# A change to a kernel

A Trainium2 kernel in raw Bass. Each change is traced through the code before it is run; then its result is given, and at the end why.

## The inputs

From the reference program:

~~~python
kernel_name = 'mk_gnn_preln_d4_gnn_r32_c1ab6c'
~~~

The reference program's inputs, by name, type and shape:

~~~text
x: float32 [3125, 128]
src: int32 [103125]
dst: int32 [103125]
edge_type_8: int32 [103125]
L0_gnn_W_root: float32 [128, 128]
L0_gnn_W_rel: float32 [128, 128]
L0_gnn_b_rel: float32 [128]
L0_gnn_gamma: float32 [128]
L0_gnn_beta: float32 [128]
L1_gnn_W_self0: float32 [128, 128]
L1_gnn_W_neigh0: float32 [128, 128]
L1_gnn_b0: float32 [128]
L1_gnn_W_self1: float32 [128, 128]
L1_gnn_W_neigh1: float32 [128, 128]
L1_gnn_b1: float32 [128]
L2_gnn_W_src: float32 [128, 128]
L2_gnn_b_src: float32 [128]
L2_gnn_W_dst: float32 [128, 128]
L2_gnn_b_dst: float32 [128]
L2_gnn_att: float32 [8, 16]
L2_gnn_bias_out: float32 [128]
L2_gnn_ln_gamma: float32 [128]
L2_gnn_ln_beta: float32 [128]
L3_gnn_w1: float32 [8, 128, 128]
L3_gnn_sl1: float32 [128, 128]
L3_gnn_b1: float32 [128]
L3_gnn_w2: float32 [8, 128, 128]
L3_gnn_sl2: float32 [128, 128]
L3_gnn_b2: float32 [128]
~~~

## The kernel

This version passes the check below. Parts that the changes do not touch are left out, as marked.

~~~python
from contextlib import ExitStack
import concourse.bass as bass
from concourse import mybir
F32 = mybir.dt.float32
I32 = mybir.dt.int32
F16 = mybir.dt.float16
B16 = mybir.dt.bfloat16
ALU = mybir.AluOpType
ACT = mybir.ActivationFunctionType
AX = mybir.AxisListType
ENG = mybir.EngineType
P = 128
N = 3125
E = 103125
NT = -(-N // P)
NP = NT * P
LAST = N - (NT - 1) * P
ET = -(-E // P)
U = 13
IT = ET // U
PARTS = ((0, 3), (3, 6), (6, 9), (9, 11), (11, U))
W = 4096 + P
PAIRS = 33
PW = PAIRS * P
PIECES = 2 * ET
PT = U
RING = 3
SEG = 4 * P
R = 8
HEADS = 8
HD = P // HEADS
RW = P + HEADS
NCH = 8
CH = NP // NCH
EPS = 1e-5
BIG = 1e30
STRIDE = 512 - P
BANKS = 8
LASTFIRST = NP - P
HI = NT
WD = 4
CELLS = HI * WD
KT = 7
STEPS_OF = 19
SLOTS = STEPS_OF + 1
EPOCHS = 84
STEPS = EPOCHS * STEPS_OF
QUARTER = STEPS // 4
GROUP = 4
WINDOWS = EPOCHS // GROUP
SPANNED = GROUP * STEPS_OF + 1
CHUNK = 112
CHUNKS = 7
DST = CHUNK * WD
BLOCKS = CHUNK * CHUNKS
assert EPOCHS % GROUP == 0 and STEPS % 4 == 0 and STEPS >= ET + BLOCKS - 1 and KT * P >= BLOCKS
assert BLOCKS * WD >= N and SLOTS % 4 == 0 and SLOTS // 4 * CELLS <= 512
assert PIECES <= PT * P and N + ET + P - 1 <= PW and ET % U == 0 and ET * P >= E and CH * 4 <= 2048
class Lane:
    def __init__(self, eng, sem):
        self.eng, self.sem, self.n = eng, sem, 0
    def after(self, *marks):
        if self.n:
            self.eng.wait_ge(self.sem, self.n)
        for sem, n in marks:
            self.eng.wait_ge(sem, n)
        return self.eng
    def need(self, *marks):
        for sem, n in marks:
            self.eng.wait_ge(sem, n)
        return self.eng
    def did(self, ins):
        ins.then_inc(self.sem, 1)
        self.n += 1
        return (self.sem, self.n)
    def now(self):
        return (self.sem, self.n)
class Dma:
    def __init__(self, sem):
        self.sem, self.n = sem, 0
    def did(self, ins):
        ins.then_inc(self.sem, 16)
        self.n += 16
        return (self.sem, self.n)
    def now(self):
        return (self.sem, self.n)
def build(nc, a, out):
    with ExitStack() as ctx:
        def sem(name):
            return ctx.enter_context(nc.semaphore(name))
        def sb(name, shape, dt=F32):
            return ctx.enter_context(nc.sbuf_tensor(name, shape, dt))
        V = Lane(nc.vector, sem("s_dve"))
        A = Lane(nc.scalar, sem("s_act"))
        T = Lane(nc.tensor, sem("s_pe"))
        G = Lane(nc.gpsimd, sem("s_pool"))
# ... lines 97 to 100 left out
        START = 16
# ... lines 102 to 106 left out
        X = sb("X", [P, NT, P])
        H = sb("H", [P, NT, P])
        trio = sb("trio", [P, 3 * NP])
        HT = trio[:, 0:NP]
# ... lines 111 to 146 left out
        sums = ctx.enter_context(nc.psum_tensor("sums", [P, BANKS * 512], F32))
        pb = [sums[:, i * 512:(i + 1) * 512] for i in range(BANKS)]
        bank = sums[:, :].rearrange("p (j c) -> p j c", c=512)
        def dram(name, shape, dt=F32):
            return nc.dram_tensor(name, shape, dt, kind="Internal").ap()
        adj = dram("adj", [P, (KT * P + SPANNED) * CELLS])
        xs_t, xd_t = dram("xs_t", [NP, RW]), dram("xd_t", [W, RW])
        rel_t = dram("rel_t", [R * NP, P])
# ... lines 155 to 169 left out
        def tmp(stack, name, shape, dt=F32):
            return stack.enter_context(nc.sbuf_tensor(name, shape, dt))
        los = tmp(dense, "edge_lo", [P, EPOCHS, STEPS_OF], F16)
        cells = tmp(dense, "edge_cell", [P, EPOCHS, STEPS_OF], F16)
        iota_lo = tmp(dense, "iota_lo", [P, P, STEPS_OF], F16)
        iota_cell = tmp(dense, "iota_cell", [P, CELLS], F16)
        steprow = tmp(dense, "steprow", [1, EPOCHS, 32], I32)
        dstf = invdeg[:, 4 * P:(4 + KT) * P].rearrange("p (k e) -> p k e", e=P)
# ... lines 178 to 193 left out
        iota_s = tmp(early, "iota_s", [P, STEPS])
        iota_ci = tmp(early, "iota_ci", [P, CELLS], I32)
        pid_i = tmp(early, "pid_i", [P, KT], I32)
        pid = tmp(early, "pid", [P, KT])
# ... lines 198 to 240 left out
        io = G.did(G.after().iota(iota_i[:, :], pattern=[[1, P]], base=0, channel_multiplier=0))
        cio = G.did(G.after().iota(iota_ci[:, :], pattern=[[1, CELLS]], base=1, channel_multiplier=0))
        G.did(G.after().memset(ident[:, :], 0.0))
        idn = G.did(G.after().affine_select(out=ident[:, :], in_=ident[:, :], compare_op=ALU.not_equal, fill=1.0,
# ... lines 245 to 258 left out
        G.did(G.after().tensor_scalar(twice, twice, 1.0, 1.0, ALU.min, ALU.add))
        relled = G.did(G.after().tensor_tensor(relf, dstf[:, :, :],
                                               dstf[:, :, 0:1].to_broadcast([P, KT, P]), ALU.subtract))
        s_seg = Dma(sem("s_segments"))
        nc.sync.wait_ge(*relled)
        s_seg.did(nc.sync.dma_start(rel_tile.rearrange("(k p) e -> p k e", p=P), relf))
        s_seg.did(nc.sync.dma_start(seg_tile[:, 3 * P:SEG].rearrange("(k p) s -> p k s", p=P), twice))
# ... lines 266 to 278 left out
        V.did(V.after().scalar_tensor_tensor(out=starts[:, :], in0=starts[:, :], scalar=float(ET - 1), in1=pid[:, :],
                                             op0=ALU.min, op1=ALU.add))
# ... lines 281 to 289 left out
        def quarters(t):
            return t.rearrange("p (j c) -> p j c", c=QUARTER)
# ... lines 292 to 295 left out
        V.did(V.after().scalar_tensor_tensor(out=digits[:, 0], in0=hi_i[:, 0], scalar=-float(P), in1=srow[:, :, :],
                                             op0=ALU.mult, op1=ALU.add))
# ... lines 298 to 329 left out
        V.did(V.after().tensor_tensor(jr, bs0, b0[:, :].unsqueeze(2).to_broadcast([1, EPOCHS, STEPS_OF]), ALU.subtract))
        V.did(V.after().tensor_scalar(step, jr, float(SLOTS // 4), None, ALU.is_ge))
        for q in (2, 3):
            V.did(V.after().scalar_tensor_tensor(out=step, in0=jr, scalar=float(q * SLOTS // 4), in1=step,
                                                 op0=ALU.is_ge, op1=ALU.add))
        V.did(V.after().tensor_scalar(jr, jr, float(CELLS), None, ALU.mult))
        V.did(V.after().scalar_tensor_tensor(out=step, in0=step, scalar=float(512 - SLOTS // 4 * CELLS), in1=jr,
                                             op0=ALU.mult, op1=ALU.add))
        b0w = b0[:, :].rearrange("p (w g) -> p w g", g=GROUP)
        V.did(V.after().tensor_scalar(b0[:, :], b0[:, :], float(CELLS), None, ALU.mult))
        V.did(V.after().tensor_copy(windowrow[:, :], b0w[:, :, 0]))
        V.did(V.after().tensor_tensor(epochrow[0:1, :, 0:GROUP], b0w,
# ... lines 342 to 347 left out
        V.did(V.after(dsts).scalar_tensor_tensor(out=quarters(rels), in0=quarters(bs[:, :]), scalar=-float(WD),
                                                 in1=bank[:, 4:8, 0:QUARTER], op0=ALU.mult, op1=ALU.add))
        V.did(V.after().tensor_scalar(inside, rels, 0.0, None, ALU.is_ge))
        V.did(V.after().scalar_tensor_tensor(out=inside, in0=rels, scalar=float(WD), in1=inside,
                                             op0=ALU.is_lt, op1=ALU.mult))
        V.did(V.after(looked).scalar_tensor_tensor(out=quarters(rels), in0=bank[:, 0:4, 0:QUARTER], scalar=float(WD),
                                                   in1=quarters(rels), op0=ALU.mult, op1=ALU.add))
        celled = V.did(V.after().scalar_tensor_tensor(out=cells[:, :, :].rearrange("p e k -> p (e k)"), in0=rels,
                                                      scalar=1.0, in1=inside, op0=ALU.add, op1=ALU.mult))
        T.need(idn, s_par.now(), celled)
        for j, n in enumerate(raw):
            tw = T.did(nc.tensor.transpose(pb[4][:, j * P:(j + 1) * P], wraw[n], ident[:, :]))
        A.need(tw)
        for j, n in enumerate(raw):
            A.did(nc.scalar.activation(Wt[n][:, :], pb[4][:, j * P:(j + 1) * P], ACT.Copy))
        wt_ready = A.now()
        last_evac = {b: wt_ready for b in (4, 5, 6, 7)}
        rot = [0]
        def groups(per_bank=4):
            for g in range(0, NT, per_bank):
                b = 4 + rot[0] % 4
                rot[0] += 1
                yield b, list(range(g, min(g + per_bank, NT)))
        def turn(src_tiles, evac, *marks):
            T.need(*marks)
            for b, tiles in groups():
                T.need(last_evac[b])
                for j, t in enumerate(tiles):
                    m = T.did(nc.tensor.transpose(pb[b][:, j * P:(j + 1) * P], src_tiles(t), ident[:, :]))
                last_evac[b] = evac(pb[b][:, 0:len(tiles) * P], tiles, m)
        def product(terms, evac, *marks, per_bank=4, width=P):
            T.need(*marks)
            for b, tiles in groups(per_bank):
                T.need(last_evac[b])
                w = width
                for j, t in enumerate(tiles):
                    for n, (lhs, rhs) in enumerate(terms):
                        m = nc.tensor.matmul(pb[b][:, j * w:(j + 1) * w], lhs[:, t * P:(t + 1) * P], rhs,
                                             start=(n == 0), stop=(n == len(terms) - 1))
                    m = T.did(m)
                last_evac[b] = evac(pb[b][:, 0:len(tiles) * w], tiles, m)
        def tiles_of(arr, tiles):
            return arr[:, tiles[0]:tiles[-1] + 1, :].rearrange("p t d -> p (t d)")
        def cols_of(arr, tiles):
            return arr[:, tiles[0] * P:(tiles[-1] + 1) * P]
        def to(dst, view, func=ACT.Copy):
            def evac(ps, tiles, m):
                A.need(m)
                return A.did(nc.scalar.activation(view(dst, tiles), ps, func))
            return evac
        def add_to_x(ps, tiles, m):
            V.after(m)
            xv = tiles_of(X, tiles)
            return V.did(nc.vector.tensor_tensor(xv, xv, ps, ALU.add))
        def plus_row(dst, row, then=None):
            def evac(ps, tiles, m):
                V.after(m)
                w = row.shape[1]
                rb = row[:, :].unsqueeze(1).to_broadcast([P, len(tiles), w])
                m = V.did(nc.vector.tensor_tensor(dst[:, tiles[0]:tiles[-1] + 1, :],
                                                  ps.rearrange("p (t d) -> p t d", d=w), rb, ALU.add))
                return then(tiles, m) if then else m
            return evac
        def plus_own(ps, tiles, m):
            V.after(m)
            m = V.did(nc.vector.tensor_tensor(tiles_of(H, tiles), ps, tiles_of(B1, tiles), ALU.add))
            A.did(A.after(m).activation(tiles_of(H, tiles), tiles_of(H, tiles), ACT.Relu))
            return m
        def tile_moments(src, tiles):
            V.after()
            for t in tiles:
                m = V.did(nc.vector.bn_stats(halves_of[:, t, :], src[:, t, :]))
            return m
        def join_moments(lo, hi):
            (me, se), (mo, so) = ((halves_of[:, lo:hi, j], halves_of[:, lo:hi, j + 1]) for j in (1, 4))
            twice_mean, diff, var = (st[n][:, lo:hi] for n in ("sum", "diff", "var"))
            V.did(V.after().tensor_tensor(diff, me, mo, ALU.subtract))
            V.did(nc.vector.tensor_tensor(var, se, so, ALU.add))
            V.did(nc.vector.tensor_tensor(twice_mean, me, mo, ALU.add))
            V.did(V.after().scalar_tensor_tensor(out=diff, in0=diff, scalar=P / 4.0, in1=diff, op0=ALU.mult, op1=ALU.mult))
            V.did(V.after().tensor_tensor(var, var, diff, ALU.add))
            m = V.did(V.after().tensor_scalar(var, var, 1.0 / P, EPS, ALU.mult, ALU.add))
            m = A.did(A.after(m).activation(st["sd"][:, lo:hi], var, ACT.Sqrt))
            V.did(V.after(m).reciprocal(st["rstd"][:, lo:hi], st["sd"][:, lo:hi]))
            return V.did(V.after().scalar_tensor_tensor(out=st["shift"][:, lo:hi], in0=twice_mean, scalar=-0.5,
                                                        in1=st["rstd"][:, lo:hi], op0=ALU.mult, op1=ALU.mult))
        def relu_tiles(tiles):
            for t in tiles:
                m = A.did(nc.scalar.activation(H[:, t, :], X[:, t, :], ACT.Relu, bias=st["shift"][:, t:t + 1],
                                               scale=st["rstd"][:, t:t + 1]))
            return m
        def turn_tiles(tiles, m, on_vector=True):
            b = 4 + rot[0] % 4
            rot[0] += 1
            T.need(m, last_evac[b])
            for j, t in enumerate(tiles):
                m = T.did(nc.tensor.transpose(pb[b][:, j * P:(j + 1) * P], H[:, t, :], ident[:, :]))
            if on_vector:
                V.need(m)
                last_evac[b] = V.did(nc.vector.tensor_copy(cols_of(HT, tiles), pb[b][:, 0:len(tiles) * P]))
            else:
                A.need(m)
                last_evac[b] = A.did(nc.scalar.activation(cols_of(HT, tiles), pb[b][:, 0:len(tiles) * P], ACT.Copy))
            return last_evac[b]
        def relu_and_turn(lo, hi, joined):
            A.need(joined)
            for g in range(lo, hi, 4):
                tiles = list(range(g, min(g + 4, hi)))
                m = turn_tiles(tiles, relu_tiles(tiles))
            return m
        s_tab = Dma(sem("s_tab"))
        def slot(t):
            return (rows if t % (2 * U) < U else win)[:, t % U, :]
        def slot_sem(t):
            return (s_row if t % (2 * U) < U else s_odd)[t % U]
        def round_hots(i):
            return (hot, pbc)[i % 2]
        def zeros_into_banks(start, stop):
            for j in range(BANKS):
                w = 1 if stop else 512
                m = nc.tensor.matmul(pb[j][:, 0:w], zeros[:, 0:P], zeros[:, 0:w], start=start, stop=stop)
            return T.did(m)
        def clear_banks():
            T.need(A.now(), V.now())
            return zeros_into_banks(start=True, stop=False)
        def sum_in_banks(table, index, ready):
            hots0, summed0 = cnt[hots_n], cnt[summed_n]
            got0 = {s: cnt[s] for s in (*s_row, *s_odd)}
            def gather_rows_of_tiles():
                nc.gpsimd.wait_ge(*tabled)
                nc.gpsimd.wait_ge(*ready)
                for t in range(ET):
                    nc.gpsimd.wait_ge(summed_n, summed0 + max(0, t - 2 * U + 1))
                    nc.gpsimd.indirect_dma_start(
                        slot(t), None, table[:, :],
                        bass.IndirectOffsetOnAxis(ap=index[:, t:t + 1], axis=0)).then_inc(slot_sem(t), 16)
            def compare_rounds():
                nc.vector.wait_ge(summed_n, summed0)
                for i in range(IT):
                    if i > 1:
                        nc.vector.wait_ge(summed_n, summed0 + (i - 1) * U)
                    for k in range(U):
                        t = i * U + k
                        made = nc.vector.tensor_scalar(round_hots(i)[:, k, :], iota[:, :], rel[:, t:t + 1], None,
                                                       ALU.is_equal)
                    made.then_inc(hots_n, 1)
            def places(i):
                return nc.values_load_multi_w_load_instructions(
                    offrow[0:1, i, 0:U], engines=(ENG.PE,), min_val=0, max_val=BANKS * 512 - P,
                    skip_runtime_bounds_check_because="clamped on the chip")[1]
            def add_tiles():
                nc.tensor.wait_ge(*placed)
                place = places(0)
                for i in range(IT):
                    nc.tensor.wait_ge(hots_n, hots0 + i + 1)
                    for k in range(U):
                        t = i * U + k
                        nc.tensor.wait_ge(slot_sem(t), got0[slot_sem(t)] + 16 * (t // (2 * U) + 1))
                        nc.tensor.matmul(sums[:, bass.ds(place[k], P)], slot(t), round_hots(i)[:, k, :],
                                         start=False, stop=False).then_inc(summed_n, 1)
                    if i < IT - 1:
                        place = places(i + 1)
            gather_rows_of_tiles()
            compare_rounds()
            add_tiles()
            closed = zeros_into_banks(start=False, stop=True)
            cnt[hots_n] += IT
            cnt[summed_n] += ET
            for s in (*s_row, *s_odd):
                cnt[s] += 16 * (IT // 2)
            return closed
        def own_into_banks(w):
            clear_banks()
            for j in range(BANKS):
                lo = j * STRIDE
                n = STRIDE if j < BANKS - 1 else 512
                nc.tensor.matmul(pb[j][:, 0:n], Wt[w][:, :], HT[:, lo:lo + n], start=False, stop=False)
        def fold_bank(j, dst, relu=False, **bias):
            lo, end = j * STRIDE, STRIDE if j < BANKS - 1 else 512
            plain = ACT.Identity if bias else ACT.Copy
            head = dst[:, lo:lo + P]
            A.did(nc.scalar.activation(head, pb[j][:, 0:P], ACT.Relu if relu and j == 0 else plain, **bias))
            m = A.did(nc.scalar.activation(dst[:, lo + P:lo + end], pb[j][:, P:end], ACT.Relu if relu else plain, **bias))
            if j:
                m = V.did(V.after(m).tensor_tensor(head, head, pb[j - 1][:, STRIDE:512], ALU.add))
                if relu:
                    m = V.did(V.after().tensor_scalar(head, head, 0.0, None, ALU.max))
            return m
        def tiles_of_bank(j):
            return list(range(3 * j, 3 * j + 3 if j < BANKS - 1 else NT))
        def turn_bank(j, src, folded, add):
            T.need(folded[j], folded[min(j + 1, BANKS - 1)])
            tiles = tiles_of_bank(j)
            for i, t in enumerate(tiles):
                m = T.did(nc.tensor.transpose(pb[j][:, i * P:(i + 1) * P], src[:, t * P:(t + 1) * P], ident[:, :]))
            last_evac[j] = add(pb[j][:, 0:len(tiles) * P], tiles, m)
            return tiles
        early.close()
        build = ExitStack()
        filled = [tmp(build, f"adj_window{j}", [P, SPANNED * CELLS]) for j in (0, 1)]
        hot_lo = [tmp(build, f"hot_lo{j}", [P, P, STEPS_OF], F16) for j in (0, 1)]
        hot_cell = [tmp(build, f"hot_cell{j}", [P, STEPS_OF, CELLS], F16) for j in (0, 1)]
        G.need(V.now(), T.now(), A.now())
        wiped = [G.did(nc.gpsimd.memset(filled[j][:, :], 0.0)) for j in (0, 1)]
        ehot_n, estep_n, ebuilt_n, eout_n = sem("s_epoch_hots"), sem("s_epoch_steps"), sem("s_epoch_built"), sem("s_epoch_out")
        s_adj = sem("s_adj_stored")
        def compare_epochs():
            V.after()
            for e in range(EPOCHS):
                if e > 1:
                    nc.vector.wait_ge(estep_n, e - 1)
                nc.vector.tensor_tensor(hot_lo[e % 2][:, :, :], iota_lo[:, :, :],
                                        los[:, e, :].unsqueeze(1).to_broadcast([P, P, STEPS_OF]), ALU.is_equal)
                nc.vector.tensor_tensor(hot_cell[e % 2][:, :, :],
                                        iota_cell[:, :].unsqueeze(1).to_broadcast([P, STEPS_OF, CELLS]),
                                        cells[:, e, :].unsqueeze(2).to_broadcast([P, STEPS_OF, CELLS]),
                                        ALU.is_equal).then_inc(ehot_n, 1)
        def count_edges():
            T.need(stepped, A.now())
            for e in range(EPOCHS):
                half = sums[:, (e % 2) * 2048:(e % 2 + 1) * 2048]
                place = nc.values_load_multi_w_load_instructions(
                    steprow[0:1, e, 0:SLOTS], engines=(ENG.PE,), min_val=0, max_val=(SPANNED - 1) * CELLS,
                    skip_runtime_bounds_check_because="made on the chip from counts")[1]
                place = [nc.s_assert_within(v, 0, 2048 - CELLS, skip_runtime_bounds_check_because="made on the chip")
                         for v in place[:STEPS_OF]] + [place[STEPS_OF]]
                if e > 1:
                    nc.tensor.wait_ge(eout_n, e - 1)
                for j in range(4):
                    nc.tensor.matmul(half[:, j * 512:j * 512 + SLOTS // 4 * CELLS], zeros[:, 0:P],
                                     zeros[:, 0:SLOTS // 4 * CELLS], start=True, stop=False)
                nc.tensor.wait_ge(ehot_n, e + 1)
                for k in range(STEPS_OF):
                    m = nc.tensor.matmul(half[:, bass.ds(place[k], CELLS)], hot_lo[e % 2][:, :, k], hot_cell[e % 2][:, k, :],
                                         start=False, stop=False)
                m.then_inc(estep_n, 1)
                if e:
                    nc.tensor.wait_ge(eout_n, e)
                    nc.tensor.matmul(half[:, 0:CELLS], ident[:, :],
                                     filled[(e - 1) // GROUP % 2][:, bass.ds(place[STEPS_OF], CELLS)],
                                     start=False, stop=False)
                for j in range(4):
                    m = nc.tensor.matmul(half[:, j * 512:j * 512 + 1], zeros[:, 0:P], zeros[:, 0:1], start=False, stop=True)
                m.then_inc(ebuilt_n, 1)
        def move_out():
            A.need(stepped)
            for w in range(WINDOWS):
                at = nc.values_load_multi_w_load_instructions(
                    epochrow[0:1, w, 0:GROUP], engines=(ENG.Activation,), min_val=0,
                    max_val=(SPANNED - SLOTS) * CELLS, skip_runtime_bounds_check_because="made on the chip from counts")[1]
                if w < 2:
                    nc.scalar.wait_ge(*wiped[w])
                else:
                    nc.scalar.wait_ge(s_adj, 16 * (w - 1))
                for g in range(GROUP):
                    e = w * GROUP + g
                    nc.scalar.wait_ge(ebuilt_n, e + 1)
                    if e:
                        nc.scalar.wait_ge(eout_n, e)
                    nc.scalar.activation(
                        filled[w % 2][:, bass.ds(at[g], SLOTS * CELLS)].rearrange("p (a c) -> p a c", a=4),
                        bank[:, (e % 2) * 4:(e % 2) * 4 + 4, 0:SLOTS // 4 * CELLS], ACT.Copy).then_inc(eout_n, 1)
        def store_windows():
            nc.sync.wait_ge(*stepped)
            for w in range(WINDOWS):
                first = nc.sync.value_load(windowrow[0:1, w:w + 1], min_val=0, max_val=KT * P * CELLS)
                nc.sync.wait_ge(eout_n, GROUP * (w + 1))
                if w:
                    nc.sync.wait_ge(s_adj, 16 * w)
                nc.sync.dma_start(adj[:, bass.ds(first, SPANNED * CELLS)], filled[w % 2][:, :]).then_inc(s_adj, 16)
        compare_epochs()
        count_edges()
        move_out()
        store_windows()
        V.need(s_x.now())
        tile_moments(X, range(NT))
        joined = join_moments(0, NT)
        T.need((ebuilt_n, EPOCHS), (eout_n, EPOCHS))
        A.need((eout_n, EPOCHS))
        V.need((estep_n, EPOCHS), (eout_n, EPOCHS))
        build.close()
        dense.close()
        dense = ExitStack()
        held = [tmp(dense, f"adj_chunk{j}", [P, CHUNK, HI, WD]) for j in (0, 1)]
        AT = tmp(dense, "sumsT", [P, NP])
        dsum = B1T[:, NP - DST:NP].rearrange("p (b w) -> p b w", w=WD)
        s_held = [Dma(sem("s_chunk0")), Dma(sem("s_chunk1"))]
        nc.sync.wait_ge(s_adj, 16 * WINDOWS)
        nc.sync.wait_ge(eout_n, EPOCHS)
        nc.sync.wait_ge(ehot_n, EPOCHS)
        nc.sync.wait_ge(ebuilt_n, EPOCHS)
        A.need(s_seg.now())
        V.need(s_seg.now())
        def load_chunk(c, b, *marks):
            for mark in marks:
                nc.sync.wait_ge(*mark)
            s_held[b].did(nc.sync.dma_start(held[b][:, :, :, :].rearrange("p b h w -> p (b h w)"),
                                            adj[:, c * CHUNK * CELLS:(c + 1) * CHUNK * CELLS]))
        def aggregate(order, first, tables, drained, evict, beside=None, after=None):
            for n, c in enumerate(order):
                b = (first + n) % 2
                T.need(s_held[b].now(), drained[n % 2])
                ps = pb[n % 2][:, 0:DST]
                for hi in range(HI):
                    m = nc.tensor.matmul(ps.rearrange("p (b w) -> p b w", w=WD), tables[:, hi, :], held[b][:, :, hi, :],
                                         start=(hi == 0), stop=(hi == HI - 1))
                m = T.did(m)
                extra = beside(c, b) if beside else m
                if n + 2 < len(order):
                    load_chunk(order[n + 2], b, m, extra)
                drained[n % 2] = evict(c, ps, m)
                if after:
                    after(n)
            return drained
        def dst_of(t, c):
            return t[:, c * DST:(c + 1) * DST]
        def keep(c, ps, m):
            A.need(m)
            return A.did(nc.scalar.activation(dst_of(AT, c), ps, ACT.Copy))
        def keep_mean(c, ps, m):
            V.need(m)
            return V.did(nc.vector.tensor_tensor(dst_of(AT, c), ps, dst_of(invdeg, c), ALU.mult))
        part = B1T[:, 0:CHUNK // 2 * 12 * WD].rearrange("p (b h w) -> p b h w", h=12, w=WD)
        def degrees(c, b):
            V.after(s_held[b].now())
            for lo in (0, CHUNK // 2):
                hv = held[b][:, lo:lo + CHUNK // 2, :, :]
                V.did(V.after().tensor_tensor(part, hv[:, :, 0:12, :], hv[:, :, 12:24, :], ALU.add))
                V.did(V.after().tensor_tensor(part[:, :, 0:6], part[:, :, 0:6], part[:, :, 6:12], ALU.add))
                V.did(V.after().tensor_tensor(part[:, :, 0:3], part[:, :, 0:3], part[:, :, 3:6], ALU.add))
                for j in (1, 2):
                    V.did(V.after().tensor_tensor(part[:, :, 0], part[:, :, 0], part[:, :, j], ALU.add))
                m = V.did(V.after().tensor_tensor(dsum[:, lo:lo + CHUNK // 2, :], part[:, :, 0], hv[:, :, 24, :], ALU.add))
            T.need(m, V.now())
            t = T.did(nc.tensor.matmul(pb[2][:, 0:DST], ones[:, :], B1T[:, NP - DST:NP],
                                       start=True, stop=True))
            V.did(V.after(t).tensor_scalar(dst_of(invdeg, c), pb[2][:, 0:DST], 1.0, None, ALU.max))
            V.did(V.after().reciprocal(dst_of(invdeg, c), dst_of(invdeg, c)))
            return m
        load_chunk(0, 0)
        load_chunk(1, 1)
        V.did(V.after().memset(AT[:, BLOCKS * WD:NP], 0.0))
        T.need(relu_and_turn(0, NT, joined))
        A.need(V.now())
        drained = aggregate(range(CHUNKS), 0, H, [A.now(), A.now()], keep, degrees)
        load_chunk(0, 1, T.now(), V.now())
        summed = A.now()
        def index_work():
            nc.vector.wait_ge(*s_in.now())
            V.did(V.after().scalar_tensor_tensor(out=relidx[:, 0:ET], in0=srcs[:, 0:ET], scalar=float(R),
                                                 in1=relidx[:, 0:ET], op0=ALU.mult, op1=ALU.add))
            V.did(V.after().tensor_tensor(rel[:, 0:ET], rel[:, 0:ET].bitcast(I32), d0[:, 0:ET], ALU.subtract))
            V.did(V.after().tensor_copy(d0row[0:1, :, 0:U], d0[0:1, 0:ET + U].rearrange("p (i k) -> p i k", k=U)))
            place, firsts = offrow[0:1, :, 0:U], d0row[0:1, :, 0:U]
            V.did(V.after(paired).scalar_tensor_tensor(out=pairrow[0:1, :, 0:U], in0=pairrow[0:1, :, 0:U], scalar=1.0,
                                                       in1=firsts, op0=ALU.mult, op1=ALU.add))
            places_of(place, firsts)
            V.did(V.after().tensor_scalar(pieceidx[:, :], pieceidx[:, :], 1, None, ALU.arith_shift_right))
            V.did(V.after().tensor_tensor(pieceidx[:, :], pieceidx[:, :], pieced[:, :], ALU.add))
            V.did(V.after(numbered, s_last.now()).tensor_copy(paircol[:, :], pair_i))
            for part in (w_sd[:, 0:RW], w_sd[:, RW:2 * RW], b_sd[:, 0:RW], b_sd[:, RW:2 * RW]):
                V.did(V.after(s_par.now()).tensor_tensor(attw[:, :], part[:, 0:P], bfull["L2_att"][:, :], ALU.mult))
                V.did(V.after().tensor_reduce(part[:, P:RW], attw[:, :].rearrange("p (h c) -> p h c", c=HD), AX.X, ALU.add))
                V.did(V.after().tensor_scalar(part[:, P:RW], part[:, P:RW], 0.2, None, ALU.mult))
            t = edge_of["begun"].bitcast(I32)
            V.did(V.after().tensor_tensor(edge_of["ended"], edge_of["ended"].bitcast(I32), t, ALU.add))
            V.did(V.after().tensor_tensor(edge_of["begun"], t, d0[:, 0:ET], ALU.add))
        def places_of(place, firsts):
            V.did(V.after().tensor_scalar(place, firsts, float(STRIDE), None, ALU.is_ge))
            for j in range(2, BANKS):
                V.did(V.after().scalar_tensor_tensor(out=place, in0=firsts, scalar=float(j * STRIDE),
                                                     in1=place, op0=ALU.is_ge, op1=ALU.add))
            V.did(V.after().scalar_tensor_tensor(out=place, in0=place, scalar=float(P),
                                                 in1=firsts, op0=ALU.mult, op1=ALU.add))
            return V.did(V.after().tensor_scalar(place, place, float(BANKS * 512 - P), None, ALU.min))
        def count_tiles(n, g):
            compare = ALU.is_le if n == "begun" else ALU.is_lt
            V.did(V.after().tensor_tensor(under, edge_of[n].unsqueeze(1).to_broadcast([P, 3, ET]),
                                          paircol[:, 3 * g:3 * g + 3].unsqueeze(2).to_broadcast([P, 3, ET]), compare))
            V.did(V.after().tensor_reduce(below[n][:, 3 * g:3 * g + 3], under, AX.X, ALU.add))
        def while_first(n):
            if n == 0:
                index_work()
            elif n < 6:
                count_tiles("begun", 2 * n - 2)
                count_tiles("begun", 2 * n - 1)
        def while_second(n):
            if n == 0:
                count_tiles("begun", 10)
                count_tiles("ended", 10)
            elif n < 6:
                count_tiles("ended", 2 * n - 2)
                count_tiles("ended", 2 * n - 1)
        T.need(summed)
        for c in range(NCH):
            b = 4 + c % 4
            T.need(last_evac[b])
            s = slice(c * CH, (c + 1) * CH)
            nc.tensor.matmul(pb[b][:, 0:CH], Wt["L0_rel"][:, :], AT[:, s], start=True, stop=False)
            m = T.did(nc.tensor.matmul(pb[b][:, 0:CH], Wt["L0_root"][:, :], HT[:, s], start=False, stop=True))
            A.need(m)
            last_evac[b] = A.did(nc.scalar.activation(B1T[:, s], pb[b][:, 0:CH], ACT.Identity,
                                                      bias=bcol["L0_b_rel"][:, 0:1]))
            V.need(last_evac[b])
            V.did(nc.vector.bn_stats(bn_chunks[:, c, :], B1T[:, c * CH:min((c + 1) * CH, N)]))
        mean, var = bn_all[:, 0:1], bn_all[:, 1:2]
        V.did(V.after().bn_aggr(bn_all[:, :], bn_chunks[:, :, :].rearrange("p c s -> p (c s)")))
        m = V.did(V.after().tensor_scalar(var, var, EPS, None, ALU.add))
        m = A.did(A.after(m).activation(bn["sd"][:, :], var, ACT.Sqrt))
        V.did(V.after(m).reciprocal(bn["rstd"][:, :], bn["sd"][:, :]))
        V.did(V.after().tensor_tensor(bn["scale"][:, :], bn["rstd"][:, :], bcol["L0_gamma"][:, :], ALU.mult))
        V.did(V.after().scalar_tensor_tensor(out=bn["shift"][:, :], in0=mean, scalar=-1.0, in1=bn["scale"][:, :],
                                             op0=ALU.mult, op1=ALU.mult))
        m = V.did(V.after().tensor_tensor(bn["shift"][:, :], bn["shift"][:, :], bcol["L0_beta"][:, :], ALU.add))
        A.need(m, T.now())
        used = T.now()
        joined = []
        for b, tiles in groups():
            m = A.did(nc.scalar.activation(cols_of(HT, tiles), cols_of(B1T, tiles), ACT.Relu, bias=bn["shift"][:, 0:1],
                                           scale=bn["scale"][:, 0:1]))
            T.need(m, last_evac[b])
            for j, t in enumerate(tiles):
                m = T.did(nc.tensor.transpose(pb[b][:, j * P:(j + 1) * P], HT[:, t * P:(t + 1) * P], ident[:, :]))
            last_evac[b] = add_to_x(pb[b][:, 0:len(tiles) * P], tiles, m)
            tile_moments(X, tiles)
            if tiles[-1] in (15, NT - 1):
                joined.append(join_moments(0 if tiles[-1] == 15 else 16, tiles[-1] + 1))
        V.need(T.now())
        relu_and_turn(0, 16, joined[0])
        h = relu_and_turn(16, NT, joined[1])
        T.need(h)
        h = A.now()
        V.need(h)
        edge_of = {"begun": B1T[:, 0:ET], "ended": B1T[:, ET:2 * ET]}
        under = B1T[:, 2 * ET:2 * ET + 3 * ET // 2].bitcast(B16).rearrange("p (g t) -> p g t", g=3)
        pair_i = B1T[:, NP - PAIRS:NP].bitcast(I32)
        G.need(h)
        G.did(G.after().iota(edge_of["begun"].bitcast(I32), pattern=[[1, ET]], base=0, channel_multiplier=0))
        numbered = G.did(G.after().iota(pair_i, pattern=[[P, PAIRS]], base=0, channel_multiplier=1))
        nc.sync.wait_ge(*h)
        s_one = Dma(sem("s_scale_ones"))
        for lo, n in ((0, P), (P, P), (2 * P, PW * HEADS // P - 2 * P)):
            s_one.did(nc.sync.dma_start(scale_t.rearrange("(a b) h -> a (b h)", b=P // HEADS)[lo:lo + n, :], ones[0:n, :]))
        s_tab.did(nc.sync.dma_start(xd_t[NP:NP + P, 0:P], ones[:, :]))
        s_tab.did(nc.sync.dma_start(xd_t[NP:NP + P, P:RW], ones[:, 0:HEADS]))
        s_last = Dma(sem("s_tile_last"))
        s_last.did(nc.sync.dma_start(edge_of["ended"].bitcast(I32), a["dst_last"].to_broadcast([P, ET])))
        T.need(h)
        drained = aggregate((6, 0, 1, 2, 3, 4, 5), 0, H, [A.now(), A.now()], keep_mean, after=while_first)
        mean = V.now()
        load_chunk(0, 1, T.now())
        def products(tiles, neighbours, own):
            b = 4 + rot[0] % 4
            rot[0] += 1
            T.need(last_evac[b])
            for j, t in enumerate(tiles):
                nc.tensor.matmul(pb[b][:, j * P:(j + 1) * P], AT[:, t * P:(t + 1) * P], Wt[neighbours][:, :],
                                 start=True, stop=False)
                m = T.did(nc.tensor.matmul(pb[b][:, j * P:(j + 1) * P], HT[:, t * P:(t + 1) * P], Wt[own][:, :],
                                           start=False, stop=True))
            return b, m
# ... lines 809 to 824 left out
        def next_rows(tiles, mark):
            T.need(mark)
            b, m = products(tiles, "L1_n1", "L1_s1")
            last_evac[b] = add_to_x(pb[b][:, 0:len(tiles) * P], tiles, m)
            tile_moments(X, tiles)
        def second_products(n):
            kept.append(V.now())
            while_second(n)
            if n:
                next_rows(summed_tiles[n - 1], kept[n - 1])
# ... lines 835 to 843 left out
        HOTS = (RING + 2) * U * RW
# ... lines 845 to 852 left out
        KH = U * HEADS
# ... lines 854 to 872 left out
        def node_rows(tiles, turned):
            T.need(turned)
            for t in tiles:
                b = 2 + t % 2
                T.need(*([last_row[b]] if b in last_row else []))
                m = T.did(nc.tensor.matmul(pb[b][:, 0:2 * RW], HT[:, t * P:(t + 1) * P], w_sd[:, :], start=True, stop=True))
                last_row[b] = m = plus_row(both, b_sd)(pb[b][:, 0:2 * RW], [t], m)
# ... lines 880 to 905 left out
        V.did(V.after().scalar_tensor_tensor(out=pairrel[:, :], in0=pairrel[:, :], scalar=1.0, in1=whole[:, :],
                                             op0=ALU.add, op1=ALU.mult))
# ... lines 908 to 918 left out
        KEPT = (512 - P) // U
        QUART = U * P // 4
        spread = pb[1][:, 0:QUART]
        rel_halves = rel_tile[0:ET, :].rearrange("t e -> (t e)").rearrange("(q w) -> q w", w=2 * QUART)
        def rel_columns(r):
            n = min(KEPT, IT - r) * U
            return nc.scalar.activation(pb[0][:, 0:n], rel[:, r * U:r * U + n], ACT.Copy)
        reled = A.did(rel_columns(0))
        tables_stored = s_tab.now()
        wiped = V.did(V.after(T.now()).memset(pairs, 0.0))
        flag_n, first_n = sem("s_flags_spread"), sem("s_begins_copied")
        edge_n, lt_n, bt_n, num_n = sem("s_edge_sums"), sem("s_logitsT"), sem("s_alphaT"), sem("s_weighted_sums")
# ... lines 931 to 938 left out
        STORED = (0, 16, 32, 48, 56, IT)
        NPARTS = len(PARTS)
        def gather_round_rows():
            nc.gpsimd.wait_ge(*tables_stored)
            for r in range(IT):
                if r >= RING:
                    nc.gpsimd.wait_ge(msg_n, r - RING + 1)
                for c, (lo, hi) in enumerate(PARTS):
                    for k in range(lo, hi):
                        t = r * U + k
                        nc.gpsimd.indirect_dma_start(
                            rows[r % RING][:, k * RW:(k + 1) * RW], None, xs_t[:, :],
                            bass.IndirectOffsetOnAxis(ap=srcs[:, t:t + 1], axis=0)).then_inc(s_rows[r % RING][c], 16)
# ... lines 952 to 966 left out
        def store_ends(lo, hi):
            nc.sync.wait_ge(alpha_n, hi)
            for h in range(HEADS):
                s_ends.did(nc.sync.dma_start(piece_t[h, lo * U:hi * U, :].rearrange("(i k) s -> k i s", k=U),
                                             ends[h * U:(h + 1) * U, lo:hi, :]))
        def feed_rounds():
            nc.sync.wait_ge(*s_seg.now())
            nc.sync.wait_ge(*tables_stored)
            for r in range(IT):
                load_round(r)
                if r - 1 in STORED[1:-1]:
                    store_ends(STORED[STORED.index(r - 1) - 1], r - 1)
            store_ends(STORED[-2], IT)
# ... lines 980 to 995 left out
        def turn_alphas(r):
            nc.tensor.wait_ge(alpha_n, r + 1)
            nc.tensor.transpose(pb[4][:, P:P + KH], alpha[:, :], ident[0:KH, 0:KH]).then_inc(bt_n, 1)
        def spread_rels(r, j):
            q = 2 * r + j // 2
            if j % 2 == 0:
                nc.tensor.wait_ge(s_relrow[q % 3], 16 * (q // 3 + 1))
            if r or j:
                nc.tensor.wait_ge(hotT_n, 4 * r + j)
            nc.tensor.matmul(spread, onerow[:, :], relrow[:, q % 3, j % 2 * QUART:(j % 2 + 1) * QUART],
                             start=True, stop=True).then_inc(spread_n, 1)
        def spread_flags(r):
            nc.tensor.wait_ge(s_flag[r % 2], 16 * (r // 2 + 1))
            nc.tensor.matmul(pb[5][0:KH, 0:SEG], heads[:, :, :].rearrange("k h j -> k (h j)"), flags[:, r % 2, :],
                             start=True, stop=True).then_inc(flag_n, 1)
        def turn_logits(r):
            nc.tensor.wait_ge(lg_n, NPARTS * (r + 1))
            nc.tensor.matmul(pb[4][0:KH, 0:P], line[:, :], ident[:, :], start=True, stop=False)
            nc.tensor.matmul(pb[4][0:KH, 0:P], lgs[:, :], ident[:, :], start=False, stop=True).then_inc(lt_n, 1)
        def add_edges():
            T.need(reled, wiped)
            for r in (0, 1):
                for j in range(4):
# ... lines 1019 to 1051 left out
        def sum_messages(r, c):
            q = NPARTS * r + c
            if c == 0:
                nc.tensor.wait_ge(hot_n, r + 1)
                nc.tensor.wait_ge(msg_n, r + 1)
            if q > 1:
                nc.tensor.wait_ge(out_n, (q - 2) // NPARTS * U + PARTS[(q - 2) % NPARTS][1])
            lo, hi = PARTS[c]
            for k in range(lo, hi):
                m = nc.tensor.matmul(pb[6 + q % 2][:, (k - lo) * P:(k - lo + 1) * P], msg[:, k * P:(k + 1) * P],
                                     hot[r % 2][:, k * P:(k + 1) * P], start=True, stop=True)
            m.then_inc(num_n, 1)
        def positive_part(r, c):
            lo, hi = PARTS[c]
            q = NPARTS * r + c
            nc.scalar.wait_ge(edge_n, q + 1)
            if r:
                nc.scalar.wait_ge(lg_n, q - NPARTS + 1)
            ev = pb[2 + q % 2][:, 0:(hi - lo) * RW].rearrange("p (k d) -> p k d", d=RW)
            nc.scalar.activation(line[:, :].rearrange("p (h k) -> p k h", k=U)[:, lo:hi, :], ev[:, :, P:RW], ACT.Copy)
            nc.scalar.activation(rl[:, c, 0:(hi - lo) * P].rearrange("p (k d) -> p k d", d=P), ev[:, :, 0:P],
                                 ACT.Relu, scale=0.8).then_inc(rl_n, 1)
        def put_sums(r, c, at):
            lo, hi = PARTS[c]
            q = NPARTS * r + c
            nc.scalar.wait_ge(num_n, q + 1)
            for k in range(lo, hi):
                if r or k:
                    nc.scalar.wait_ge(out_n, r * U + k)
                nc.scalar.activation(pairs[:, bass.ds(at[k], P)], pb[6 + q % 2][:, (k - lo) * P:(k - lo + 1) * P],
                                     ACT.Copy).then_inc(out_n, 1)
        def move_rounds():
            A.need(wiped)
            positive_part(0, 0)
            positive_part(0, 1)
# ... lines 1087 to 1115 left out
        def turned_hots(r, j):
            nc.vector.wait_ge(spread_n, 4 * r + j + 1)
            if r > 1 and j == 0:
                nc.vector.wait_ge(edge_n, NPARTS * (r - 1))
            nc.vector.tensor_scalar(hotT[r % 2][:, j * QUART:(j + 1) * QUART], spread, paircol[:, 0:1], None,
                                    ALU.is_equal).then_inc(hotT_n, 1)
# ... lines 1122 to 1134 left out
        def messages(r):
            nc.vector.wait_ge(bt_n, r + 1)
            av = pb[4][:, P:P + KH].rearrange("p (h k) -> p k h", k=U).unsqueeze(3).to_broadcast([P, U, HEADS, HD])
            nc.vector.tensor_tensor(msg.rearrange("p (k h c) -> p k h c", h=HEADS, c=HD),
                                    rows[r % RING].rearrange("p (k d) -> p k d", d=RW)[:, :, 0:P]
                                    .rearrange("p k (h c) -> p k h c", c=HD),
                                    av, ALU.mult).then_inc(msg_n, 1)
# ... lines 1142 to 1224 left out
        def halves(v):
            return v.rearrange("h (t s) -> h t s", s=2)
# ... lines 1227 to 1231 left out
        for g in range(0, PAIRS, 4):
            js = range(g, min(g + 4, PAIRS))
            b = g // 4 % 4
            T.need(*([praw_in[b]] if b in praw_in else []))
            for j in js:
                m = nc.tensor.transpose(pb[b][:, (j - g) * P:(j - g + 1) * P], pairs[:, j * P:(j + 1) * P], ident[:, :])
# ... lines 1238 to 1260 left out
        m = V.did(V.after().tensor_tensor(ppart[:, :], ppart[:, :], pb[4][:, 0:KH], ALU.mult))
        nc.gpsimd.wait_ge(*m)
        nc.gpsimd.wait_ge(*s_one.now())
        s_put = Dma(sem("s_scale_put"))
        for j in range(PT):
            s_put.did(nc.gpsimd.indirect_dma_start(
                scale_t[:, :], bass.IndirectOffsetOnAxis(ap=pieceidx[:, j:j + 1], axis=0),
                ppart[:, j * HEADS:(j + 1) * HEADS], None))
# ... lines 1269 to 1290 left out
        def add_to_h(ps, tiles, m):
            V.after(m)
            hv = tiles_of(H, tiles)
            return V.did(nc.vector.tensor_tensor(hv, hv, ps, ALU.add))
# ... lines 1295 to 1302 left out
        def normed_rows(tiles):
            for t in tiles:
                m = A.did(nc.scalar.activation(H[:, t, :], H[:, t, :], ACT.Identity, bias=st["shift"][:, t:t + 1],
                                               scale=st["rstd"][:, t:t + 1]))
            return m
        def gamma_and_beta(tiles, normed):
            hv = H[:, tiles[0]:tiles[-1] + 1, :]
            gamma, beta = (bfull[n][:, :].unsqueeze(1).to_broadcast([P, len(tiles), P])
                           for n in ("L2_ln_gamma", "L2_ln_beta"))
            V.did(V.need(normed).tensor_tensor(hv, hv, gamma, ALU.mult))
            return V.did(V.after().tensor_tensor(hv, hv, beta, ALU.add))
        def plus_gelu(tiles, gelued):
            xv = tiles_of(X, tiles)
            V.did(V.need(gelued).tensor_tensor(xv, xv, tiles_of(H, tiles), ALU.add))
            tile_moments(X, tiles)
# ... lines 1318 to 1329 left out
        def scaled_rows(tiles):
            V.after()
            for t in tiles:
                m = V.did(nc.vector.tensor_scalar(H[:, t, :], X[:, t, :], st["rstd"][:, t:t + 1], st["shift"][:, t:t + 1],
                                                  ALU.mult, ALU.add))
            return m
        def relu_columns(n):
            b = 4 + n % 4
            T.need(scaled[n], last_evac[b])
            for j, t in enumerate(fours[n]):
                m = T.did(nc.tensor.transpose(pb[b][:, j * P:(j + 1) * P], H[:, t, :], ident[:, :]))
            A.need(m)
            last_evac[b] = A.did(nc.scalar.activation(cols_of(HT, fours[n]), pb[b][:, 0:len(fours[n]) * P], ACT.Relu))
            turned.append(last_evac[b])
# ... lines 1344 to 1348 left out
        def columns_turned(t):
            T.need(turned[t // 4])
            if t % 4 == 0 and t // 4 + 2 < len(fours):
                relu_columns(t // 4 + 2)
                if t // 4 + 3 < len(fours):
                    scaled.append(scaled_rows(fours[t // 4 + 3]))
# ... lines 1355 to 1360 left out
        def relation_tables(weights, columns_of):
            T.need(weights)
            for t in range(NT):
                sl = t % len(stage)
                columns_of(t)
                for half in (0, 1):
# ... lines 1367 to 1372 left out
                    if half == 0:
                        A.need(m, s_rt[sl].now())
                        last_evac[b] = ma = A.did(nc.scalar.activation(dst, pb[b][:, :], ACT.Copy))
                    else:
                        V.need(m, s_rt[sl].now())
                        last_evac[b] = mv = V.did(nc.vector.tensor_copy(dst, pb[b][:, :]))
# ... lines 1379 to 1382 left out
            for s in s_rt[1:]:
                nc.gpsimd.wait_ge(*s.now())
            V.need(s_rt[1].now(), s_rt[3].now())
            return s_rt[0].now()
# ... lines 1387 to 1414 left out
def kernel(**inputs):
# ... lines 1416 to 1424 left out
    def by_tile(v, fill):
        return np.concatenate([v, np.full((KT * P - ET) * P, fill, v.dtype)]).reshape(KT, P, P).transpose(1, 0, 2)
# ... lines 1427 to 1440 left out
    aps = {n: nc.dram_tensor("in_" + n, v.shape, mybir.dt.from_np(v.dtype), kind="ExternalInput").ap()
           for n, v in arrays.items()}
    out = nc.dram_tensor("out", (N, P), F32, kind="ExternalOutput").ap()
# ... lines 1444 to 1447 left out
~~~

## The check

Each version is built for the chip and then run in the instruction-level simulator with its race detector on. The run must end, and the outputs must be finite and agree with the reference within bounds. A version can fail by a data race, a semaphore race, a deadlock, NaN or inf, wrong values, a read of memory that it has not written, or a refusal by the build. The simulator fills memory that was never written with NaN and refuses most reads of bytes that still belong to an earlier tile. The race detector takes semaphore waits and drains, with what follows from them, as order. Queue order serves between TensorE's matmuls and transposes, except in the row-tile case below; on another engine it does not order a compute instruction's write after an earlier compute instruction's read, whatever the distance. It also counts as data races, when nothing orders them, two engines on one PSUM bank and 32-partition quadrant, reads included; two matmuls from different row tiles of one tiling mode into one bank and quadrant; and two Pool instructions in which different Q7 cores both read or both write the same 16 partitions, the cores being counted from each operand's start partition. A wait on an engine's compute instruction covers its earlier compute instructions. Most reads of SBUF or PSUM bytes last written under another tensor's name are refused, padding included.

## Change 1, to the kernel above

~~~diff
--- before.py
+++ after.py
@@ -548,7 +548,7 @@
         hot_lo = [tmp(build, f"hot_lo{j}", [P, P, STEPS_OF], F16) for j in (0, 1)]
         hot_cell = [tmp(build, f"hot_cell{j}", [P, STEPS_OF, CELLS], F16) for j in (0, 1)]
         G.need(V.now(), T.now(), A.now())
-        wiped = [G.did(nc.gpsimd.memset(filled[j][:, :], 0.0)) for j in (0, 1)]
+        wiped = [G.did(nc.gpsimd.memset(filled[j][:, SLOTS * CELLS * (1 - j):], 0.0)) for j in (0, 1)]
         ehot_n, estep_n, ebuilt_n, eout_n = sem("s_epoch_hots"), sem("s_epoch_steps"), sem("s_epoch_built"), sem("s_epoch_out")
         s_adj = sem("s_adj_stored")
         def compare_epochs():
@@ -595,12 +595,16 @@
                 at = nc.values_load_multi_w_load_instructions(
                     epochrow[0:1, w, 0:GROUP], engines=(ENG.Activation,), min_val=0,
                     max_val=(SPANNED - SLOTS) * CELLS, skip_runtime_bounds_check_because="made on the chip from counts")[1]
-                if w < 2:
-                    nc.scalar.wait_ge(*wiped[w])
-                else:
+                if w == 0:
+                    nc.scalar.wait_ge(*relled)
+                elif w == 1:
+                    nc.scalar.wait_ge(*wiped[1])
+                elif w:
                     nc.scalar.wait_ge(s_adj, 16 * (w - 1))
                 for g in range(GROUP):
                     e = w * GROUP + g
+                    if e == 1:
+                        nc.scalar.wait_ge(*wiped[0])
                     nc.scalar.wait_ge(ebuilt_n, e + 1)
                     if e:
                         nc.scalar.wait_ge(eout_n, e)
~~~

### Trace

1. Hunks in order.
 - The memset of `filled[j]` starts at column `SLOTS * CELLS * (1 - j)`. It touches `filled[0]`, `filled[1]` and the Pool lane.
 - In `move_out`, window 0 waits on `relled` instead of `wiped[0]`, window 1 keeps `wiped[1]`, and later windows keep `s_adj`.
 - A new `if e == 1` waits on `wiped[0]` on the Scalar queue.

2. Numbers: NT = 25, `CELLS` = 25*4 = 100, `SLOTS` = 20 and `SPANNED` = 4*19+1 = 77. Each `filled` tensor is [128, 7700]. For j=0 the memset covers 2000:7700. For j=1 it covers 0:7700, which is unchanged. Both are legal fp32 SBUF writes on Pool. Columns 0:2000 of `filled[0]` now depend on another writer.

3. Does epoch 0 write all of 0:2000? The activation writes `bass.ds(at[g], SLOTS * CELLS)`, 2000 columns, viewed as 4 x 500. Its source is `bank[:, 0:4, 0:500]`, whose four start matmuls each clear and write 500 columns. The place is `epochrow[0:1, 0, 0]`. The subtrahend of `b0w` is on an omitted line, but `windowrow` is `b0w[:, :, 0]` and the store puts column 0 of the window at that value. The first epoch of a window must therefore sit at offset 0 for the passing version to be right. Epoch 0 covers 0:2000 exactly, with no hole before column 2000.

4. Does epoch 0 race with the memset, which may still run? The Scalar write is columns 0:2000 and the Pool write is 2000:7700. They share no byte, and SBUF has no bank rule like that of PSUM.

5. `filled[0]` may lie on bytes of tensors freed by `early.close()`. Formerly Scalar inherited `G.need(V.now(), T.now(), A.now())` through `wiped[0]`. What orders epoch 0's write after those old accesses now?
 - Vector: epoch 0 waits `ebuilt_n` >= 1. PE reached that after `ehot_n` >= 1, and `compare_epochs` opened with `V.after()`, which waits for the full Vector count.
 - PE: its own earlier transposes, the `wraw` reads included, precede the `ebuilt_n` matmul in PE order, and the wait covers them.
 - Scalar: `T.need(stepped, A.now())` makes PE wait for the earlier Scalar work, so `ebuilt_n` brings it back. Queue order alone is not relied on.
 - Pool: `relled` is the mark of the last printed Pool operation before the memsets, and a wait on it covers the earlier iotas and `affine_select`. This is what the replacement wait supplies.

6. DMAs out of early bytes: could `s_seg` still read `twice` or `relf`? `dstf`, from which `relf` is computed, is inside `invdeg`, which is not an early tensor. The declarations of `relf` and `twice` are omitted. The old memset did not wait on `s_seg` in a printed line either, and the new chain has the same Vector, PE and Scalar marks. Any Pool operation or wait inside the omitted stretches after `relled` is unseen and not guessed at.

7. Epoch 1: Scalar waits `wiped[0]`, `ebuilt_n` >= 2, `eout_n` >= 1, then writes `at[1]` to `at[1]+2000`. With `at[1]` up to 1900 this reaches 3900, across the memset region. The first wait orders it after the memset, and `eout_n` orders it after epoch 0. Epochs 2 and 3 on the same engine follow those waits.

8. PE reads: at e=1 it waits `eout_n` >= 1 and reads 100 columns at `place[19]`. The new epoch starts at most 19 blocks after the old one, so the read ends at 2000 or earlier and stays in epoch 0's write. It needs no memset. At e=2 the wait `eout_n` >= 2 implies `wiped[0]`, and the read is within epoch 1's block. At e=4 it reads window 0 after `eout_n` >= 4.

9. The store of window 0 reads all 7700 columns after `eout_n` >= 4. That count includes epoch 1's Scalar instruction, behind `wiped[0]`. Columns 0:2000 come from epoch 0 and the rest from the memset or later epochs, all under the name of `filled[0]`. The values equal the former ones, since epoch 0 overwrote those zeros anyway.

10. Window 1 waits `wiped[1]` before e=4. Window 2 waits `s_adj` >= 16, and window 20, the last, waits 304. None of this has moved. `build.close()` is preceded by waits for `eout_n` >= 84, which imply both memsets.

11. Semaphores: `relled`, `wiped[0]` and `wiped[1]` are rising counts of the Pool lane, with no clear. `relled` is also awaited by the sync queue. Deadlock: the memsets wait only for marks taken before `move_out` starts, so no cycle arises. The closure uses `wiped` before the later rebinding.

12. Nothing printed fails. The riskiest access is epoch 0's write into `filled[0][:, 0:2000]` over freed early bytes. It is closed by `nc.scalar.wait_ge(ebuilt_n, e + 1)` with `nc.scalar.wait_ge(*relled)`. The residual risk is an unseen Pool operation after `relled`. The forecast is that the version should pass.

Verdict before the run: it passes the check (chance of passing: 88 in 100).

### Result

The version passed the check.

## Why change 1 passed

A near version failed with a data race:

~~~text
RaceCondition: Single-core race (core 0)
WRITE(adj_window0) without proper synchronization with prior op READ(dst_rows) which is Pool instruction #15, but this WRITE is only synchronized with Pool instructions through #11.
Prior Instruction I-122 :  PL TensorCopy wait:S[s_pool]>=9 out=[dt.float32@trio_set+6912:[[9600, 128], [1, 896]]] in=[dt.int32@dst_rows_set:[[896, 128], [1, 896]]]  update:S[s_pool]++1
Current Instruction I-15039 : ACT Activation out=[dt.float32@adj_window0_set:R[Activation_tmp_15037][[7700, 128], [1, 2000]]] in=[dt.float32@sums_set:[[4096, 128], [512, 4], [1, 500]], 0, 1, 0] func=ActivationFunctionType.Copy  update:S[s_epoch_out]++1
~~~

From that version to this one:

~~~diff
--- before.py
+++ after.py
@@ -596,5 +596,7 @@
                     epochrow[0:1, w, 0:GROUP], engines=(ENG.Activation,), min_val=0,
                     max_val=(SPANNED - SLOTS) * CELLS, skip_runtime_bounds_check_because="made on the chip from counts")[1]
-                if w == 1:
+                if w == 0:
+                    nc.scalar.wait_ge(*relled)
+                elif w == 1:
                     nc.scalar.wait_ge(*wiped[1])
                 elif w:
~~~

The easiest place to break was epoch 0's Scalar write of `filled[0][:, 0:2000]`. The memset of `filled[0]` no longer covers these columns, so `wiped[0]` was moved to `e == 1`. That mark had also carried, through the Pool lane, the order after Pool's earlier reads of buffers freed by `early.close()`.

The near version had no wait for `w == 0`. Its message names I-15039, the write to `adj_window0` with 2000 columns, against I-122, a Pool TensorCopy that reads `dst_rows` (Pool instruction #15). The write was ordered only through Pool #11. The bytes are evidently shared, and nothing ordered that read before the write.

`nc.scalar.wait_ge(*relled)` closes it. The copy wrote 896 columns at `trio` offset 6912, which fits `dstf` (7 x 128). The instruction marked `relled` reads `dstf` and is issued through `G.after()`, so its mark comes later than the copy's. By the checker's stated rule, a wait on an engine's compute instruction covers its earlier compute instructions.

Vector, PE and earlier Scalar accesses reach the write through `V.after()`, `ehot_n`, `T.need(stepped, A.now())` and `nc.scalar.wait_ge(ebuilt_n, e + 1)`. Pool's memset starts at column 2000, so it shares no byte with epoch 0's write, and `wiped[0]` precedes epoch 1.

On a chip. No chip run of this version is shown, and a pass in the simulator leaves that open.

The trace in hindsight. Step 5 decided it: it asked what replaced the Pool order once carried by `wiped[0]` and named `relled`. It listed iotas and `affine_select`, while the pair in the near run was the `dst_rows` copy, which stands in left-out lines; the same mark covers it.

Step 9 is false in "Columns 0:2000 come from epoch 0": by step 7's own bound `at[1]` is at most 1900, so epoch 1 rewrites at least columns 1900:2000. The coverage conclusion stands.

Step 3's offset 0 and the 19-block bound of steps 7 and 8 were inferred past left-out lines. The pass agrees with them for this input. It also settles, for the checker, step 6's doubt over `twice` and the doubt over Pool operations after `relled`.

To carry over. When a wait on a memset is delayed because the first write no longer overlaps it, check what else that wait ordered, such as the same engine's earlier reads of freed buffers whose bytes the new tile takes, and find a mark that still covers them.
